# A change to a kernel

A Trainium2 kernel in raw Bass. Each change is traced through the code before it is run; then its result is given, and at the end why.

## The inputs

From the reference program:

~~~python
kernel_name = 'mk_prb_d1_jaxref_r4_d58d8e'
_drawn_inputs = setup_inputs
def setup_inputs(seed: int=0):
    np.random.seed(seed)
    _w = jnp.asarray
    def _L0_attn_setup():
        import jax, jax.numpy as jnp
        import numpy as np
        D_MODEL = 256
        N_HEADS = 16
        D_HEAD = D_MODEL // N_HEADS
        SEQ = 1024
        BATCH = 1
        key = jax.random.key(seed)
        kx, kq, kk, kv, ko = jax.random.split(key, 5)
        scale = (1.0 / D_MODEL) ** 0.5
        return {'x': jax.random.normal(kx, (BATCH, SEQ, D_MODEL), dtype=jnp.float32), 'W_Q': jax.random.normal(kq, (D_MODEL, D_MODEL), dtype=jnp.float32) * scale, 'W_K': jax.random.normal(kk, (D_MODEL, D_MODEL), dtype=jnp.float32) * scale, 'W_V': jax.random.normal(kv, (D_MODEL, D_MODEL), dtype=jnp.float32) * scale, 'W_o': jax.random.normal(ko, (D_MODEL, D_MODEL), dtype=jnp.float32) * scale}
    _L0_attn_in = _L0_attn_setup()
    def _L0_ffn_setup():
        import jax, jax.numpy as jnp
        import numpy as np
        E = 16
        F_C = 2.0
        D = 256
        I = 4 * D
        IS = 2 * D
        B, S = (4, 256)
        key = jax.random.key(seed)
        ks = jax.random.split(key, 8)
        w = 0.02
        return {'hidden_states': jax.random.normal(ks[0], (B, S, D), dtype=jnp.float32), 'gate_w': jax.random.normal(ks[1], (E, D), dtype=jnp.float32) * w, 'Wg': jax.random.normal(ks[2], (E, I, D), dtype=jnp.float32) * w, 'Wu': jax.random.normal(ks[3], (E, I, D), dtype=jnp.float32) * w, 'Wd': jax.random.normal(ks[4], (E, D, I), dtype=jnp.float32) * w, 'Sg': jax.random.normal(ks[5], (IS, D), dtype=jnp.float32) * w, 'Su': jax.random.normal(ks[6], (IS, D), dtype=jnp.float32) * w, 'Sd': jax.random.normal(ks[7], (D, IS), dtype=jnp.float32) * w}
    _L0_ffn_in = _L0_ffn_setup()
    _d = {'L0_attn_x': _L0_attn_in['x'], 'L0_attn_W_Q': _L0_attn_in['W_Q'], 'L0_attn_W_K': _L0_attn_in['W_K'], 'L0_attn_W_V': _L0_attn_in['W_V'], 'L0_attn_W_o': _L0_attn_in['W_o'], 'L0_ffn_gate_w': _L0_ffn_in['gate_w'], 'L0_ffn_Wg': _L0_ffn_in['Wg'], 'L0_ffn_Wu': _L0_ffn_in['Wu'], 'L0_ffn_Wd': _L0_ffn_in['Wd'], 'L0_ffn_Sg': _L0_ffn_in['Sg'], 'L0_ffn_Su': _L0_ffn_in['Su'], 'L0_ffn_Sd': _L0_ffn_in['Sd']}
    _x0 = _d['L0_attn_x']
    _d['L0_attn_x'] = jax.random.normal(jax.random.fold_in(jax.random.key(seed), 1), (1, 4096, 256), dtype=_x0.dtype)
    del _x0
    return _d
def setup_inputs(seed=0):
    import zlib
    import numpy as np
    out = dict(_drawn_inputs(seed))
    spreads = {}
    factors = {'L0_ffn_gate_w': 8.0,
     'L0_ffn_Wg': 8.0,
     'L0_ffn_Wu': 8.0,
     'L0_ffn_Wd': 8.0,
     'L0_attn_W_Q': 8.0,
     'L0_attn_W_K': 8.0,
     'L0_attn_W_V': 8.0,
     'L0_attn_W_o': 8.0,
     'L0_ffn_Sg': 8.0,
     'L0_ffn_Su': 8.0,
     'L0_ffn_Sd': 8.0}
    for name, (base, spread) in spreads.items():
        noise = np.random.default_rng([zlib.crc32(name.encode()), seed]).standard_normal(out[name].shape)
        drawn = base * np.exp(spread * noise) if base else spread * noise
        out[name] = jnp.asarray(drawn.astype(out[name].dtype))
    for name, factor in factors.items():
        out[name] = (out[name] * factor).astype(out[name].dtype)
    return out
~~~

## The kernel

This version passes the check below. Parts that the changes do not touch are left out, as marked.

~~~python
import concourse.bass as bass
from concourse import mybir
from contextlib import ExitStack
F32 = mybir.dt.float32
F32R = mybir.dt.float32r
BF16 = mybir.dt.bfloat16
I32 = mybir.dt.int32
U32 = mybir.dt.uint32
ACT = mybir.ActivationFunctionType
ALU = mybir.AluOpType
AX = mybir.AxisListType
P = 128
T = 4096
# ... lines 14 to 17 left out
E = 16
CAP = 2 * T // E
IE = 4 * D
IS = 2 * D
NT = T // P
GT = 512
NG = T // GT
TG = GT // P
VW = 32
VD = DH + 1
HG = 4
# ... lines 29 to 40 left out
    def sb(self, name, shape, dt=F32):
        return self.ctx.enter_context(self.nc.sbuf_tensor(name, shape, dt))
    def bank(self, name, dt=F32, n=1):
        return self.ctx.enter_context(self.nc.psum_tensor(name, [P, 512 * n], dt))
    def sem(self, name):
        return self.ctx.enter_context(self.nc.semaphore(name))
class Chain:
    def __init__(self, eng, sem, per=0, i=0):
        self.eng, self.sem, self.n, self.first = eng, sem, 0, (i * per if per else 0)
        self.per = per
    def __call__(self, ins):
        self.n += 1
        ins.then_inc(self.sem, 1)
        self.eng.wait_ge(self.sem, self.first + self.n)
    def done(self):
        assert not self.per or self.n == self.per, self.n
def wait_alone(k, eng, sem, value):
    eng.wait_ge(sem, value)
    eng.sem_inc(k.s_alone[eng.engine], 1)
def constants(nc, k):
    k.identf = k.sb("identf", [P, P])
    k.half = [k.sb(f"half{n}", [P, P], BF16) for n in range(2)]
    k.before = k.sb("before", [P, P], BF16)
    k.onesf = k.sb("onesf", [P, P])
    k.onesb = k.sb("onesb", [P, P], BF16)
# ... lines 66 to 68 left out
    with nc.Block() as block:
        @block.gpsimd
        def _(eng):
# ... lines 72 to 79 left out
            ]:
                eng.affine_select(out=buf[:, :], in_=buf[:, :], pattern=[[st, P]], compare_op=op, fill=fill,
                                  base=base, channel_multiplier=ch).then_inc(s, 1)
            for i in range(2):
                rows = slice(i * HALF, (i + 1) * HALF)
                eng.wait_ge(s, len(fills) + 2 + 6 * i)
                for n in range(2):
# ... lines 87 to 90 left out
                    ]:
                        eng.affine_select(out=buf[rows, :], in_=buf[rows, :], pattern=[[st, P]], compare_op=op,
                                          fill=fill, base=ch * n * HALF, channel_multiplier=ch).then_inc(s, 1)
def project(nc, k, x, wq, wk, wv, gate, shared):
    ctx = ExitStack()
    c = Core(nc, ctx)
    with ctx:
# ... lines 98 to 104 left out
        ST = c.sb("p_st", [P, TG, 6])
# ... lines 106 to 128 left out
        with nc.Block() as block:
            @block.sync
            def _(eng):
# ... lines 132 to 167 left out
                eng.wait_ge(k.soft.s_dq, 16)
# ... lines 169 to 174 left out
            def _(eng):
                eng.dma_start(k.ones.rearrange("r (p n) -> (r p) n", n=P), k.onesf[0:2 * T // P, :]).then_inc(s_shd, 16)
# ... lines 177 to 180 left out
            def _(eng):
                ch = Chain(eng, s_dve)
# ... lines 183 to 188 left out
                def norm(i, s):
# ... lines 190 to 200 left out
                    eng.tensor_scalar(VE[:, :], MV[:, :, 1], EPS, None, ALU.add).then_inc(s_ve, 1)
# ... lines 202 to 227 left out
                def rest(i, s):
                    g = 2 * i + s
                    for m in range(4):
                        eng.wait_ge(s_hi, 4 * g + m + 1)
                        eng.scalar_tensor_tensor(out=PTS[s][:, m, 1, :], in0=pQ[m][:, :],
                                                 scalar=0.25 if m < 2 else 1.0,
                                                 in1=PTS[s][:, m, 0, :].bitcast(F32), op0=ALU.mult,
                                                 op1=ALU.subtract).then_inc(s_lo, 1)
                for s in range(2):
                    eng.sem_inc(s_vst[s], 16)
# ... lines 238 to 253 left out
            def _(eng):
                for s in range(2):
                    eng.sem_inc(s_pst[s], 64)
                    eng.sem_inc(s_xst[s], 16)
# ... lines 258 to 286 left out
            def _(eng):
                eng.sem_inc(s_xs, 2)
                eng.sem_inc(s_vev, 2)
                eng.sem_inc(s_lo, 4)
# ... lines 291 to 322 left out
class Scores:
    def __init__(self, k):
        self.k = k
        k.TH = k.sb("r_th", [P, E], I32)
        k.BIT = k.sb("r_bit", [P, E], I32)
        k.CAND = k.sb("r_cand", [P, E], I32)
        k.GE = k.sb("r_ge", [P, E, NT], BF16)
        k.CN = k.sb("r_cn", [P, E])
        k.MK = k.sb("r_mk", [P, E], I32)
        k.RUN = k.sb("r_run", [P, E, NT])
        k.IOTA = k.sb("r_iota", [P, 32])
        k.PCOL = k.sb("r_pcol", [P, 1])
        k.TROW = k.sb("r_trow", [P, NT])
# ... lines 336 to 341 stand in the diff
            k.sem(f"r_{n}") for n in ("d", "lg", "exp", "dq", "sst", "io"))
    def gpsimd(self, eng):
        k = self.k
        eng.iota(k.IOTA[:, :], [[1, 32]], base=0, channel_multiplier=0, allow_small_or_imprecise_dtypes=True)
        eng.iota(k.PCOL[:, :], [[1, 1]], base=0, channel_multiplier=1, allow_small_or_imprecise_dtypes=True)
        eng.iota(k.TROW[:, :], [[P, NT]], base=0, channel_multiplier=0, allow_small_or_imprecise_dtypes=True)
        eng.memset(k.ZB[:, :], 0.0)
        eng.memset(k.RUN[:, :, :], 1.0).then_inc(self.s_io, 1)
        eng.wait_ge(self.s_io, 1)
        eng.memset(k.RUN[:, :, 0:1], 0.0)
    def scalar(self, eng):
        eng.wait_ge(self.s_lg, 1)
        eng.activation(self.k.SC[:, :, :], self.k.SC[:, :, :], ACT.Exp).then_inc(self.s_exp, 1)
    def sync(self, eng):
        eng.wait_ge(self.s_st, 1)
        eng.dma_start(self.k.table.rearrange("(t p) w -> p t w", p=P)[:, :, D:TW],
                      self.ST[:, :, :]).then_inc(self.s_dq, 16)
    def vector(self, eng):
        k, MX, ST, SC = self.k, self.MX, self.ST, self.k.SC
        ch = Chain(eng, self.s_d)
        by_t = SC[:, :, :].rearrange("p e t -> p t e")
        wide = MX[:, None, :].to_broadcast([P, E, NT])
        ch(eng.tensor_reduce(MX[:, :], by_t, AX.X, ALU.max))
        eng.tensor_tensor(SC[:, :, :], SC[:, :, :], wide, ALU.subtract).then_inc(self.s_lg, 1)
        eng.wait_ge(self.s_exp, 1)
        ch(eng.tensor_reduce(MX[:, :], by_t, AX.X, ALU.add))
        ch(eng.reciprocal(MX[:, :], MX[:, :]))
        ch(eng.tensor_tensor(SC[:, :, :], SC[:, :, :], wide, ALU.mult))
        eng.tensor_copy(ST[:, :, :], by_t).then_inc(self.s_st, 1)
        ch(eng.memset(k.TH[:, :], 0))
        ch(eng.memset(k.BIT[:, :], 1 << 30))
        count(eng, k, ch)
def count(eng, k, step):
    step(eng.tensor_tensor(k.CAND[:, :], k.TH[:, :], k.BIT[:, :], ALU.bitwise_or))
    step(eng.tensor_tensor(k.GE[:, :, :], k.SC[:, :, :],
                           k.CAND[:, :, None].bitcast(F32).to_broadcast([P, E, NT]), ALU.is_ge))
    eng.tensor_reduce(k.CN[:, :], k.GE[:, :, :], AX.X, ALU.add).then_inc(k.s_cn, 1)
    step(eng.tensor_scalar(k.BIT[:, :], k.BIT[:, :], 1, None, ALU.logical_shift_right))
class Tokens:
# ... lines 381 to 391 left out
    def weights(self, eng, e, s, wgu, wd):
        for buf, v in zip((wgu[:, 0, :, :], wgu[:, 1, :, :], wd[:, :, :]), self.views):
# ... lines 394 to 396 left out
    def gather(self, eng, i, s):
        wait_alone(self.k, eng, self.s_ig[s], 16 * i + 16)
        for t in range(TG):
            eng.indirect_dma_start(out=self.XG[s][t][:, :], out_offset=None, in_=self.k.table[:, :],
                                   in_offset=bass.IndirectOffsetOnAxis(ap=self.IG[s][:, t:t + 1], axis=0)
                                   ).then_inc(self.s_g[s], 16)
# ... lines 403 to 465 stand in the diff
                          ALU.mult).then_inc(self.s_oh, 1)
    def rows_pe(self, eng, t, s, acc):
        eng.wait_ge(self.s_oh, t + 1)
        for q in range(E // 4):
            last = eng.matmul(acc[:, q * P:(q + 1) * P],
                              self.OHI[s][:, 4 * q:4 * q + 4, :, :].rearrange("p e a b -> p (e a b)"),
                              self.OLO[s][:, 4 * q:4 * q + 4, :].rearrange("p e l -> p (e l)"),
                              start=False, stop=False, skip_group_check=True)
        last.then_inc(self.s_ohf, 1)
    def close_pe(self, eng, acc):
        k = self.k
        eng.matmul(acc[:, :], k.ZB[:, 0:P], k.ZB[:, :], start=False, stop=True,
                   skip_group_check=True).then_inc(self.s_acc, 1)
    def turn_pe(self, eng, acc):
        eng.wait_ge(self.s_idf, 1)
        v = self.IDF[:, :].rearrange("p (q m) -> p q m", m=P)
        for f in range(4):
            for a in range(2):
                col = 32 * f + 16 * a
                last = eng.matmul(acc[0:16, f * P:(f + 1) * P], self.k.identf[:, col:col + 16],
                                  v[:, :, f * 32:(f + 1) * 32], start=a == 0, stop=a == 1)
        last.then_inc(self.s_fin, 1)
    def close_dve(self, eng, acc):
        eng.wait_ge(self.s_acc, 1)
        eng.tensor_copy(self.IDF[:, :], acc[:, :]).then_inc(self.s_idf, 1)
    def turn_dve(self, eng, acc):
        eng.wait_ge(self.s_fin, 1)
        eng.tensor_copy(self.IDU[:, :].rearrange("h (q f l) -> h q f l", q=E // 4, l=32),
                        acc[0:16, :].rearrange("h (f q l) -> h q f l", f=4, l=32)).then_inc(self.s_ids, 1)
# ... lines 495 to 499 left out
def attend(nc, k, shared):
# ... lines 501 to 504 left out
    NKB = T // P
    BANKS, HEADS, SLOTS, PBUF = 4, 3, 8, 3
    TILES = [(g, j) for g in range(NHG) for j in (range(NQ) if g % 2 == 0 else range(NQ - 1, -1, -1))]
    LAST = len(TILES) - 1
# ... lines 509 to 511 left out
    BLOCK = [(t, b) for t in range(len(TILES)) for b in range(BLOCKS[t])]
    with ctx:
        KT = [c.sb(f"a_k{n}", [HALF + KM, 2, T], F32R) for n in range(2)]
        QT = [c.sb(f"a_q{n}", [HALF + KM, 2, GT], F32R) for n in range(SLOTS)]
        V = [c.sb(f"a_v{n}", [P, NKB, HG * VD + VW - VD]) for n in range(2)]
# ... lines 517 to 525 left out
        pO = c.bank("a_po")
# ... lines 527 to 529 left out
        s_one, s_pad, s_mb, s_mf, s_nm, s_sp = (c.sem(f"a_{n}") for n in ("one", "pad", "mb", "mf", "snm", "sp"))
        s_st, s_ex, s_pv, s_ev, s_rd = (c.sem(f"a_{n}") for n in ("st", "ex", "pv", "ev", "srd"))
# ... lines 532 to 537 stand in the diff
        def columns(t, r, kc):
            return GT if kc < TILES[t][1] else (r + 1) * P
# ... lines 540 to 546 left out
        UNITS = [units(t) for t in range(LAST + 1)]
# ... lines 548 to 551 left out
            t, b = BLOCK[blk]
            return b >= NB * TILES[t][1]
# ... lines 554 to 559 stand in the diff
            for blk in range(ALL):
                both = 2 * (GT - skipped(blk)) <= GT
                todo.append([("score", blk, heads, i) for heads in ([(0, 1)] if both else [(0,), (1,)]) for i in range(2)])
            out, issued, blk, pv, col = [], {}, 0, 0, skipped(0)
            while pv < ALL:
                items, pieces, room = [], [], CHUNK
                while blk < ALL and len(items) < HEADS and (blk < pv + PBUF):
                    items.append((blk, len(todo[blk]) - 1))
# ... lines 568 to 572 left out
                while pv < ALL and pv in issued and (room > 0 or short):
# ... lines 574 to 576 left out
                    pieces.append((pv, col, end))
# ... lines 578 to 587 left out
                out.append((items, pieces))
            return out
        WINDOWS = windows()
        BEGIN = {BLOCK[blk][0]: n for n, (items, _) in reversed(list(enumerate(WINDOWS))) for blk, _ in items}
        OVER = {BLOCK[blk][0]: n for n, (_, pieces) in enumerate(WINDOWS) for blk, _, end in pieces}
        def plan():
            n = len(WINDOWS)
# ... lines 595 to 600 stand in the diff
                      for items, pieces in WINDOWS]
            at = [sum(length[:w]) for w in range(n + 1)]
            due = [BEGIN[t] - SPAN for t in range(LAST + 1)]
            first = [u for t in range(LAST + 1) if due[t] <= 0 for u in UNITS[t] + [("max", t)]]
            rest = [u for t in range(LAST + 1) if due[t] > 0 for u in UNITS[t] + [("max", t)]]
            goals = []
            for t in range(LAST + 1):
                if due[t] > 0:
                    done = sum(cost(u) for u in rest if u[1] <= t) + sum(cost(u) for ls in others[:due[t]] for u in ls)
                    goals.append((at[due[t]], done))
            lists, done, owed, room = [], 0, 0, 0
            for w in range(n):
                rate = max([(y - done) / (x - at[w]) for x, y in goals if x > at[w]], default=0)
                owed += sum(cost(u) for u in others[w])
# ... lines 615 to 617 left out
                done += paid
                lists.append([])
                while rest and room >= cost(rest[0]) / 2:
                    t = rest[0][1]
                    if t >= SLOTS and w < BEGIN[t - SLOTS + 1] + 5:
# ... lines 623 to 681 left out
        with nc.Block() as block:
            @block.sync
            def _(eng):
# ... lines 685 to 693 left out
                def store_rows(t):
                    g, j = TILES[t]
                    eng.wait_ge(s_mf, BANKS + AT["out", t] + 1)
                    eng.dma_start(av[:, j * NB:(j + 1) * NB, g * HG * DH:(g + 1) * HG * DH],
                                  AN[t % 2][:, :, :]).then_inc(s_as[t % 2], 16)
                def store_max(t):
                    eng.wait_ge(s_mf, BANKS + AT["max", t] + 1)
# ... lines 701 to 706 left out
                for n in range(SLOTS):
                    fetch_q(n)
                    if n == 1:
                        for p in range(2):
                            for i in range(2):
                                eng.dma_start(KT[p][i * HALF + KR:i * HALF + KM, :, :].bitcast(F32),
                                              k.ones[:, None, :].to_broadcast([2, 2, T])).then_inc(s_one, 16)
# ... lines 714 to 735 left out
                for t in range(2):
                    eng.wait_ge(s_as[t], 16 * (LAST + 1) // 2)
# ... lines 738 to 740 left out
                eng.wait_ge(s_one, 64)
# ... lines 742 to 745 left out
            def _(eng):
                for p in range(2):
                    eng.memset(V[p][:, :, HG * VD:], 0.0).then_inc(s_pad, 1)
                soft.gpsimd(eng)
                eng.wait_ge(s_ws, 16 * len(shared))
                for n in range(len(shared)):
                    eng.tensor_copy(k.WSH[n][:, :, 0, :], k.WSH[n][:, :, 1, :].bitcast(F32)).then_inc(s_wh, 1)
                    eng.wait_ge(s_wh, n + 1)
                    eng.tensor_tensor(k.WSH[n][:, :, 1, :], k.WSH[n][:, :, 1, :].bitcast(F32),
                                      k.WSH[n][:, :, 0, :].bitcast(F32), ALU.subtract).then_inc(s_wl, 1)
                    eng.wait_ge(s_wl, n + 1)
            @block.vector
            def _(eng):
                def unit(u, ps):
                    _, t, heads, r, kc, i = u
                    w, mp = columns(t, r, kc), MP[t % 2][:, :, :].rearrange("p (i a r) n -> p i a r n", i=2, r=NB)
                    eng.tensor_reduce(mp[:, i, heads[0]:heads[-1] + 1, r, kc],
                                      ps[:, 0:len(heads) * w].rearrange("p (a n) -> p a n", n=w),
                                      AX.X, ALU.max).then_inc(s_mf, 1)
                    if AT[u] == FINAL[t]:
                        eng.wait_ge(s_mf, BANKS + AT[u] + 1)
                        eng.tensor_reduce(NM[t % 2][:, :], MP[t % 2][:, :, 0:TILES[t][1] + 1], AX.X, ALU.max,
                                          negate=True).then_inc(s_nm, 1)
                def maxima(t, ps):
# ... lines 770 to 774 left out
                    eng.tensor_tensor(nb[:, 1, :], ps[0:HG * NB, 0:P], nb[:, 0, :].bitcast(F32),
                                      ALU.subtract).then_inc(s_mf, 1)
                def bit(n, ps):
                    eng.tensor_scalar(k.MK[:, :], ps[:, 0:E], CAP - 0.5, None, ALU.is_ge).then_inc(s_mf, 1)
# ... lines 779 to 786 stand in the diff
                        eng.wait_ge(s_as[t % 2], 16 * (t // 2))
                    eng.reciprocal(RD[t % 2][:, :, :], v[:, :, :, DH]).then_inc(s_rd, 1)
                    eng.wait_ge(s_rd, t + 1)
                    eng.tensor_tensor(AN[t % 2][:, :, :].rearrange("p b (h d) -> p b h d", h=HG), v[:, :, :, 0:DH],
                                      RD[t % 2][:, :, :, None].to_broadcast([P, NB, HG, DH]),
                                      ALU.mult).then_inc(s_mf, 1)
                for n, u in enumerate(USES):
# ... lines 794 to 796 left out
                        unit(u, ps)
                    elif u[0] == "max":
# ... lines 799 to 804 stand in the diff
            def _(eng):
                for n in range(NQ):
# ... lines 807 to 818 left out
                def rows(t):
                    eng.wait_ge(s_pv, START[t + 1])
                    eng.copy(OT[t % 2][:, :], pO[:, :]).then_inc(s_ev, 1)
                for w, row in enumerate(STREAM):
# ... lines 823 to 825 left out
                    for t in range(LAST + 1):
# ... lines 827 to 829 left out
            def _(eng):
                def unit(u, ps):
# ... lines 832 to 840 left out
                    seen[t].add(kc)
                    w = columns(t, r, kc)
                    tile = slice(i * HALF, i * HALF + KR)
                    for n, a in enumerate(heads):
                        last = eng.matmul(ps[:, n * w:(n + 1) * w], QT[t % SLOTS][tile, a, r * P:(r + 1) * P],
                                          KT[g % 2][tile, a, kc * GT:kc * GT + w], start=n == 0, stop=kc < j,
                                          skip_group_check=True)
                    if kc < j:
                        last.then_inc(s_mb, 1)
                def unit_mask(u):
                    _, t, heads, r, kc, i = u
                    if kc == TILES[t][1]:
                        w, lo = (r + 1) * P, slice(i * HALF, (i + 1) * HALF)
                        for n in range(1, len(heads) + 1):
                            for m in range(2):
                                last = eng.matmul(pM[AT[u] % BANKS][:, n * w - P:n * w], k.half[m][lo, :],
                                                  k.maskqk[m][lo, :], start=False, stop=m == 1, skip_group_check=True)
                        last.then_inc(s_mb, 1)
                def maxima(t, ps):
                    eng.wait_ge(s_nm, t + 1)
                    return eng.transpose(ps[0:HG * NB, 0:P], NM[t % 2][:, :], k.identf[:, :])
# ... lines 862 to 867 stand in the diff
                        last = eng.transpose(ps[:, r * P:(r + 1) * P], OT[t % 2][:, r * P:(r + 1) * P], k.identf[:, :])
                    return last
                def use(u):
                    n = AT[u]
                    ps = pM[n % BANKS]
                    if n >= BANKS:
                        eng.wait_ge(s_mf, n + 1)
                    if u[0] == "unit":
                        unit(u, ps)
                        return
                    if u[0] == "max":
# ... lines 879 to 884 stand in the diff
                def score(u):
# ... lines 886 to 893 left out
                    for m, a in enumerate(heads):
                        last = eng.matmul(ps[:, m * w:(m + 1) * w], KT[TILES[t][0] % 2][tile, a, b * P:(b + 1) * P],
                                          QT[t % SLOTS][tile, a, off:GT], start=m == 0, stop=not diagonal(blk),
                                          skip_group_check=True)
                    if not diagonal(blk):
                        last.then_inc(s_st, 1)
                def score_mask(u):
                    _, blk, heads, i = u
                    if diagonal(blk):
                        ps, w, lo = pS[NTH[u] % HEADS], GT - skipped(blk), slice(i * HALF, (i + 1) * HALF)
                        for m in range(len(heads)):
                            for q in range(2):
                                last = eng.matmul(ps[:, m * w:m * w + P], k.half[q][lo, :], k.maskkq[q][lo, :],
                                                  start=False, stop=q == 1, skip_group_check=True)
                        last.then_inc(s_st, 1)
                def piece(blk, lo, hi):
# ... lines 910 to 913 left out
                    for h in range(HG):
                        last = eng.matmul(pO[h * VW:(h + 1) * VW, lo:hi], V[TILES[t][0] % 2][:, b, h * VD:h * VD + VW],
                                          PR[blk % PBUF][:, h, lo:hi], start=b == lo == 0, stop=b == BLOCKS[t] - 1,
                                          skip_group_check=True)
# ... lines 918 to 920 left out
                eng.sem_inc(s_mf, BANKS)
# ... lines 922 to 925 left out
                eng.wait_ge(s_one, 64)
# ... lines 927 to 943 left out
def low(eng, parts, whole):
    return eng.tensor_tensor(parts[1], whole, parts[0].bitcast(F32), ALU.subtract)
def mix(nc, k, x, wo, sg, su, sd, out):
    ctx = ExitStack()
    c = Core(nc, ctx)
    IC = IS // P
    WG, WU, WD, WO = range(4)
    ROWS = 2
    LISTED = NT // ROWS // IC
    with ctx:
# ... lines 954 to 964 left out
        pI = c.bank("m_pi")
        pG = [c.bank(f"m_pg{n}") for n in range(2)]
# ... lines 967 to 973 stand in the diff
        s_t, s_ah, s_al, s_xh, s_xl = (c.sem(f"m_{n}") for n in ("t", "ah", "al", "xh", "xl"))
# ... lines 975 to 979 left out
        with nc.Block() as block:
            @block.sync
            def _(eng):
# ... lines 983 to 986 left out
                for s in range(2):
                    fetch(s, s)
                    eng.sem_inc(s_out[s], 16)
# ... lines 990 to 992 left out
                for g in range(NG):
                    if g == LISTED:
                        lists.finish_sync(eng)
# ... lines 996 to 1004 left out
            def _(eng):
                for g in range(NG):
                    i, s = g // 2, g % 2
                    eng.wait_ge(s_dn, IC * g + IC)
# ... lines 1009 to 1018 left out
            def _(eng):
                with eng.Fori(0, NG // 2) as i:
                    for s in range(2):
                        g = 2 * i + s
                        for ic in range(IC):
# ... lines 1024 to 1029 left out
                            eng.activation(G[ic % 2][:, :], pG[ic % 2][:, :], ACT.Gelu).then_inc(s_gl, 1)
# ... lines 1031 to 1033 left out
            def _(eng):
                def group(i, s, listed):
                    g = 2 * i + s
                    for ic in range(IC):
                        m = IC * g + ic
                        if not listed and i == LISTED // 2 and s == 0 and ic == 1:
                            lists.close_dve(eng, pI)
                        if not listed and i == LISTED // 2 and s == 0 and ic == 3:
                            lists.turn_dve(eng, pI)
# ... lines 1043 to 1046 left out
                        eng.tensor_tensor(HF[ic % 2][:, :], G[ic % 2][:, :], pU[ic % 2][:, :],
                                          ALU.mult).then_inc(s_h, 1)
                        eng.wait_ge(s_hh, m + 1)
                        low(eng, (HP[ic % 4][:, HIGH, :], HP[ic % 4][:, LOW, :]),
# ... lines 1051 to 1057 stand in the diff
                    for t in range(TG):
# ... lines 1059 to 1065 stand in the diff
                for i in range(LISTED // 2, NG // 2):
                    for s in range(2):
                        group(i, s, False)
            @block.tensor
            def _(eng):
                def product(ps, lhs, rhs, terms, first=True, last=True):
                    n = [(d, a, b) for d in terms for a, b in PAIRS]
                    for q, (d, a, b) in enumerate(n):
                        ins = eng.matmul(ps, lhs(d, a), rhs(d, b), start=first and q == 0,
                                         stop=last and q == len(n) - 1, skip_group_check=True)
                    return ins
                def up(g, s, ic):
                    eng.wait_ge(s_h, IC * g + ic + 1)
                    for w, ps in ((WG, pG), (WU, pU)):
# ... lines 1080 to 1082 left out
                def rows(lhs, rhs, terms, first, last):
                    for t in range(TG):
                        ins = product(pO[t // 2][:, (t % 2) * D:(t % 2 + 1) * D],
                                      lambda d, a: lhs(d, a)[:, t * P:(t + 1) * P], rhs, terms,
                                      first and t % 2 == 0, last)
                    return ins
                eng.sem_inc(s_h, 2)
# ... lines 1090 to 1096 stand in the diff
                    for d in range(DC):
                        eng.wait_ge(s_al, DC * g + d + 1)
                        for t in range(TG):
                            last = eng.transpose(pT[:, t * P:(t + 1) * P], A[s][:, t, d * P:(d + 1) * P],
                                                 k.identf[:, :])
# ... lines 1102 to 1109 stand in the diff
                    rows(lambda d, a: AT[:, d, a, :], lambda d, b: W[WO][:, d, b, :], range(DC), True, False)
                    for ic in range(IC):
                        if ic + 2 < IC:
                            up(g, s, ic + 2)
                        eng.wait_ge(s_hl, IC * g + ic + 1)
                        rows(lambda c_, a: HP[ic % 4][:, a, :], lambda c_, b: W[WD][:, ic, b, :], [ic],
# ... lines 1116 to 1122 stand in the diff
                    for s in range(2):
                        group(i, s, True)
                lists.close_pe(eng, pI)
# ... lines 1126 to 1128 left out
def experts(nc, k, out):
    ctx = ExitStack()
    c = Core(nc, ctx)
    IC = IE // P
    AHEAD = 3
    with ctx:
        WGU = [k.tokens.WGU, c.sb("e_wgu1", [P, 2, DC, IE])]
        WD = [k.tokens.WD, c.sb("e_wd1", [P, IC, D])]
        WGUP = c.sb("e_wgup", [P, IC, 2, 2 * DC, P], F32R)
        WDP = c.sb("e_wdp", [P, IC, 2, D], F32R)
# ... lines 1139 to 1147 left out
        pG = [c.bank(f"e_pg{n}") for n in range(2)]
        pU = [c.bank(f"e_pu{n}") for n in range(2)]
        pO = [c.bank(f"e_po{n}") for n in range(2)]
        s_w = k.tokens.s_w
        s_iy = [c.sem(f"e_siy{s}") for s in range(2)]
        s_t, s_xh, s_xl, s_w4, s_sc, s_add = (c.sem(f"e_{n}") for n in ("t", "sxh", "sxl", "w4", "sc", "add"))
# ... lines 1154 to 1164 left out
        with nc.Block() as block:
            @block.sync
            def _(eng):
# ... lines 1168 to 1174 left out
                with eng.Fori(0, E // 2) as i:
                    for s in range(2):
# ... lines 1177 to 1179 left out
                        wait_alone(k, eng, s_dl, IC * (e + 1))
# ... lines 1181 to 1188 left out
            def _(eng):
                with eng.Fori(0, E // 2) as i:
                    for s in range(2):
# ... lines 1192 to 1197 left out
                        for t in range(TG):
                            eng.indirect_dma_start(out=rows, out_offset=bass.IndirectOffsetOnAxis(
                                ap=IY[s][:, t:t + 1], axis=0), in_=Y[s][t][:, :], in_offset=None,
                                compute_op=ALU.add).then_inc(s_sc, 16)
                        eng.wait_ge(s_sc, 64 * e + 64)
                        eng.sem_inc(s_add, 1)
# ... lines 1204 to 1206 left out
            def _(eng):
# ... lines 1208 to 1226 left out
                with eng.Fori(0, E // 2) as i:
                    for s in range(2):
                        e = 2 * i + s
                        for ic in range(IC):
# ... lines 1231 to 1233 left out
                            eng.activation(G[ic % 2][:, :], pG[ic % 2][:, :], ACT.Gelu).then_inc(s_gl, 1)
# ... lines 1235 to 1242 left out
            def _(eng):
                def low_gate_up(i, s, ic):
                    m = IC * (2 * i + s) + ic
                    eng.wait_ge(s_guh, m + 1)
                    eng.tensor_tensor(WGUP[:, ic, LOW, :, :], gate_up(s, ic), WGUP[:, ic, HIGH, :, :].bitcast(F32),
                                      ALU.subtract).then_inc(s_gul, 1)
                def low_down(i, s, ic):
                    m = IC * (2 * i + s) + ic
                    eng.wait_ge(s_dh, m + 1)
                    eng.tensor_tensor(WDP[:, ic, LOW, :], WD[s][:, ic, :], WDP[:, ic, HIGH, :].bitcast(F32),
                                      ALU.subtract).then_inc(s_dl, 1)
                def tokens(e, s):
                    for d in range(DC):
                        eng.wait_ge(s_xh, DC * e + d + 1)
                        eng.tensor_tensor(XT[s][:, d, LOW, :], pT[d][:, :], XT[s][:, d, HIGH, :].bitcast(F32),
                                          ALU.subtract).then_inc(s_xl, 1)
# ... lines 1259 to 1264 left out
                with eng.Fori(0, E // 2) as i:
                    for s in range(2):
# ... lines 1267 to 1271 left out
                        for ic in range(IC):
                            m = IC * e + ic
                            eng.wait_ge(s_gl, m + 1)
                            eng.tensor_tensor(HF[ic % 2][:, :], G[ic % 2][:, :], pU[ic % 2][:, :],
                                              ALU.mult).then_inc(s_h, 1)
                            low_gate_up(*ahead(i, s, ic))
                            eng.wait_ge(s_hh, m + 1)
                            eng.tensor_tensor(HP[ic % 4][:, LOW, :], HF[ic % 2][:, :],
                                              HP[ic % 4][:, HIGH, :].bitcast(F32), ALU.subtract).then_inc(s_hl, 1)
# ... lines 1281 to 1283 left out
                        eng.wait_ge(s_dn, IC * (e + 1) + IC)
                        eng.wait_ge(s_w4, e + 1)
                        eng.wait_ge(s_add, e + 1)
                        for t in range(TG):
                            eng.tensor_scalar(Y[s][t][:, :], pO[t // 2][:, (t % 2) * D:(t % 2 + 1) * D],
                                              W4[s][:, t:t + 1], None, ALU.mult).then_inc(s_oe, 1)
            @block.tensor
            def _(eng):
# ... lines 1292 to 1319 left out
                eng.sem_inc(s_h, 2)
                eng.sem_inc(s_oe, TG)
                eng.sem_inc(s_xl, DC)
                eng.sem_inc(s_add, 2)
                eng.sem_inc(s_dn, IC)
# ... lines 1325 to 1392 left out
~~~

## The check

Each version is built for the chip and then run in the instruction-level simulator with its race detector on. The run must end, and the outputs must be finite and agree with the reference within bounds. A version can fail by a data race, a semaphore race, a deadlock, NaN or inf, wrong values, a read of memory that it has not written, or a refusal by the build. The simulator fills memory that was never written with NaN and refuses most reads of bytes that still belong to an earlier tile.

## Change 1, to the kernel above

~~~diff
--- before.py
+++ after.py
@@ -336,6 +336,7 @@
         k.ZB = k.sb("r_zb", [P, 512], BF16)
         k.s_cn = k.sem("r_scn")
         k.s_bis = k.sem("r_bis")
+        k.s_slot, k.s_msk = k.sem("r_slot"), k.sem("r_msk")
         self.MX = k.sb("r_mx", [P, NT])
         self.ST = k.sb("r_st", [P, NT, E])
         self.s_d, self.s_lg, self.s_exp, self.s_dq, self.s_st, self.s_io = (
@@ -403,63 +404,24 @@
 class Lists:
     def __init__(self, c, k):
         self.k = k
-        self.ABV = c.sb("l_abv", [P, E, NT], BF16)
-        self.EQU = c.sb("l_equ", [P, E, NT], BF16)
-        self.N = c.sb("l_n", [P, E])
-        self.SA = c.sb("l_sa", [P, E, NT])
-        self.SE = c.sb("l_se", [P, E, NT])
-        self.SLI = c.sb("l_sli", [P, E, NT], I32)
-        self.HII = c.sb("l_hii", [P, E, NT], I32)
-        self.LOI = c.sb("l_loi", [P, E, NT], I32)
-        self.HI = c.sb("l_hi", [P, E, NT])
-        self.LO = c.sb("l_lo", [P, E, NT])
-        self.OHI = [c.sb(f"l_ohi{s}", [P, E, 2, 16], BF16) for s in range(2)]
-        self.ONE = [c.sb(f"l_one{s}", [P, E, 16], BF16) for s in range(2)]
-        self.OLO = [c.sb(f"l_olo{s}", [P, E, 32], BF16) for s in range(2)]
+        self.OHI = [c.sb(f"l_ohi{s}", [P, E, 2, 16], BF16) for s in range(4)]
+        self.ONE = [c.sb(f"l_one{s}", [P, E, 16], BF16) for s in range(4)]
+        self.OLO = [c.sb(f"l_olo{s}", [P, E, 32], BF16) for s in range(4)]
         self.IDF = c.sb("l_idf", [P, 512])
         self.IDU = c.sb("l_idu", [16, E * 32], U32)
-        self.s_d, self.s_msk, self.s_pre, self.s_slot, self.s_one, self.s_oh, self.s_ohf = (
-            c.sem(f"l_{n}") for n in ("d", "msk", "pre", "slot", "sone", "oh", "ohf"))
+        self.s_one, self.s_oh, self.s_ohf = (c.sem(f"l_{n}") for n in ("sone", "oh", "ohf"))
         self.s_acc, self.s_idf, self.s_fin, self.s_ids, self.s_dq = (
             c.sem(f"l_{n}") for n in ("acc", "sidf", "fin", "ids", "dq"))
-    def slots_dve(self, eng, banks):
-        k, flat = self.k, lambda b: b[:, :, :].rearrange("p e t -> p (e t)")
-        ch = Chain(eng, self.s_d)
-        th = k.TH[:, :, None].bitcast(F32).to_broadcast([P, E, NT])
-        eng.tensor_tensor(self.ABV[:, :, :], k.SC[:, :, :], th, ALU.is_gt).then_inc(self.s_msk, 1)
-        eng.tensor_tensor(self.EQU[:, :, :], k.SC[:, :, :], th, ALU.is_equal).then_inc(self.s_msk, 1)
-        eng.wait_ge(self.s_pre, 1)
-        for S, tot in ((self.SA, banks[0]), (self.SE, banks[2])):
-            ch(eng.tensor_tensor_scan(flat(S), flat(k.RUN), tot[:, :], 0.0, ALU.mult, ALU.add))
-        ch(eng.tensor_copy(self.N[:, :], self.SA[:, :, NT - 1]))
-        for S, tot, loc in ((self.SA, *banks[0:2]), (self.SE, *banks[2:4])):
-            ch(eng.tensor_tensor(flat(S), flat(S), tot[:, :], ALU.subtract))
-            ch(eng.tensor_tensor(flat(S), flat(S), loc[:, :], ALU.add))
-        ch(eng.tensor_tensor(self.SE[:, :, :], self.SE[:, :, :],
-                             self.N[:, :, None].to_broadcast([P, E, NT]), ALU.add))
-        for S, M in ((self.SA, self.ABV), (self.SE, self.EQU)):
-            ch(eng.scalar_tensor_tensor(flat(S), flat(S), -float(T), flat(M), ALU.add, ALU.mult))
-        ch(eng.scalar_tensor_tensor(flat(self.SLI), flat(self.SA), float(T), flat(self.SE), ALU.add, ALU.add))
-        ch(eng.tensor_scalar(flat(self.HII), flat(self.SLI), 5, None, ALU.logical_shift_right))
-        ch(eng.tensor_scalar(flat(self.LOI), flat(self.SLI), 31, None, ALU.bitwise_and))
-        ch(eng.tensor_copy(flat(self.HI), flat(self.HII)))
-        ch(eng.tensor_copy(flat(self.LO), flat(self.LOI)))
-        eng.sem_inc(self.s_slot, 1)
-        eng.sem_inc(self.s_ohf, 2)
-    def slots_pe(self, eng, banks, acc):
-        k, flat = self.k, lambda b: b[:, :, :].rearrange("p e t -> p (e t)")
-        for n, (ps, w, m) in enumerate(zip(banks, (k.onesb, k.before) * 2, (self.ABV,) * 2 + (self.EQU,) * 2)):
-            eng.wait_ge(self.s_msk, n // 2 + 1)
-            last = eng.matmul(ps[:, :], w[:, :], flat(m), start=True, stop=True)
-        last.then_inc(self.s_pre, 1)
-        eng.matmul(acc[:, :], k.ZB[:, 0:P], k.ZB[:, :], start=True, stop=False, skip_group_check=True)
+    def open_pe(self, eng, acc):
+        eng.sem_inc(self.s_ohf, 4)
+        eng.matmul(acc[:, :], self.k.ZB[:, 0:P], self.k.ZB[:, :], start=True, stop=False, skip_group_check=True)
     def rows_dve(self, eng, t, s):
         k = self.k
         eng.wait_ge(self.s_ohf, t + 1)
         eng.tensor_tensor(self.ONE[s][:, :, :], k.IOTA[:, None, 0:16].to_broadcast([P, E, 16]),
-                          self.HI[:, :, bass.ds(t, 1)].to_broadcast([P, E, 16]), ALU.is_equal).then_inc(self.s_one, 1)
+                          k.RUN[:, :, bass.ds(t, 1)].to_broadcast([P, E, 16]), ALU.is_equal).then_inc(self.s_one, 1)
         eng.tensor_tensor(self.OLO[s][:, :, :], k.IOTA[:, None, :].to_broadcast([P, E, 32]),
-                          self.LO[:, :, bass.ds(t, 1)].to_broadcast([P, E, 32]), ALU.is_equal)
+                          k.SC[:, :, bass.ds(t, 1)].to_broadcast([P, E, 32]), ALU.is_equal)
         eng.wait_ge(self.s_one, t + 1)
         eng.tensor_scalar(self.OHI[s][:, :, 0, :], self.ONE[s][:, :, :], k.PCOL[:, 0:1], None, ALU.mult)
         eng.tensor_scalar(self.OHI[s][:, :, 1, :], self.ONE[s][:, :, :], k.TROW[:, bass.ds(t, 1)], None,
@@ -532,6 +494,14 @@
         s_as = [c.sem(f"a_as{n}") for n in range(2)]
         s_ws, s_wh, s_wl = (c.sem(f"a_{n}") for n in ("sws", "wh", "wl"))
         soft = k.soft
+        def flat(b):
+            return b.rearrange("p e t -> p (e t)")
+        FREE = V[0][:, :, :].rearrange("p b w -> p (b w)")
+        SA, SE = FREE[:, 0:E * NT], FREE[:, E * NT:2 * E * NT]
+        SLI, HII, LOI = (FREE[:, n * E * NT:(n + 1) * E * NT].bitcast(I32) for n in (2, 3, 4))
+        ABV = k.GE[:, :, :]
+        EQU = soft.ST[:, :, :].rearrange("p t e -> p (t e)").bitcast(BF16)[:, 0:E * NT].rearrange("p (e t) -> p e t", t=NT)
+        SLOT_STEPS = [0, 3, 4, 6]
         SPAN = 5
         BITS = 32
         CHUNK = 3 * P
@@ -554,6 +524,8 @@
         def cost(u):
             if u[0] == "unit":
                 return len(u[2]) * columns(u[1], u[3], u[4]) + 62
+            if u[0] == "slot":
+                return (2000, 600, 2000, 4800)[u[1]]
             return {"max": 700, "out": 900, "bit": 2000}[u[0]]
         def windows():
             todo = []
@@ -595,6 +567,8 @@
             others = [[] for _ in range(n)]
             for t in range(LAST):
                 others[OVER[t] + 1].append(("out", t))
+            for m in range(4):
+                others[BEGIN[LAST] - 44 + 4 * m].append(("slot", m))
             for b in range(BITS):
                 others[BEGIN[LAST] - 50 - 4 * (BITS - b)].append(("bit", b))
             length = [100 + sum(60 + GT - skipped(blk) for blk, _ in items) / 2 + sum(2 * (y - x) for _, x, y in pieces)
@@ -779,8 +753,36 @@
                     eng.wait_ge(s_mf, BANKS + AT["bit", n] + 1)
                     step = Chain(eng, k.s_bis, 4, n)
                     step(eng.copy_predicated(k.TH[:, :], k.MK[:, :], k.CAND[:, :]))
-                    count(eng, k, step)
-                    step.done()
+                    if n < BITS - 1:
+                        count(eng, k, step)
+                        step.done()
+                    else:
+                        th = k.TH[:, :, None].bitcast(F32).to_broadcast([P, E, NT])
+                        eng.tensor_tensor(ABV, k.SC[:, :, :], th, ALU.is_gt).then_inc(k.s_msk, 1)
+                        eng.tensor_tensor(EQU, k.SC[:, :, :], th, ALU.is_equal).then_inc(k.s_msk, 1)
+                def slot(n, ps):
+                    step = Chain(eng, k.s_slot)
+                    step.n = SLOT_STEPS[n]
+                    S = (SA, SE)[n // 2]
+                    if n % 2 == 0:
+                        step(eng.tensor_tensor_scan(S, flat(k.RUN[:, :, :]), ps[:, :], 0.0, ALU.mult, ALU.add))
+                        if n == 0:
+                            step(eng.tensor_copy(k.CN[:, :], S.rearrange("p (e t) -> p e t", t=NT)[:, :, NT - 1]))
+                        step(eng.tensor_tensor(S, S, ps[:, :], ALU.subtract))
+                    else:
+                        step(eng.tensor_tensor(S, S, ps[:, :], ALU.add))
+                    eng.sem_inc(s_mf, 1)
+                    if n == 3:
+                        step(eng.tensor_tensor(SE.rearrange("p (e t) -> p e t", t=NT),
+                                               SE.rearrange("p (e t) -> p e t", t=NT),
+                                               k.CN[:, :, None].to_broadcast([P, E, NT]), ALU.add))
+                        for V_, M in ((SA, ABV), (SE, EQU)):
+                            step(eng.scalar_tensor_tensor(V_, V_, -float(T), flat(M), ALU.add, ALU.mult))
+                        step(eng.scalar_tensor_tensor(SLI, SA, float(T), SE, ALU.add, ALU.add))
+                        step(eng.tensor_scalar(HII, SLI, 5, None, ALU.logical_shift_right))
+                        step(eng.tensor_scalar(LOI, SLI, 31, None, ALU.bitwise_and))
+                        step(eng.tensor_copy(flat(k.RUN[:, :, :]), HII))
+                        step(eng.tensor_copy(flat(k.SC[:, :, :]), LOI))
                 def rows(t, ps):
                     v = ps[:, :].rearrange("p (b h w) -> p b h w", b=NB, w=VW)
                     if t > 1:
@@ -799,6 +801,8 @@
                         maxima(u[1], ps)
                     elif u[0] == "bit":
                         bit(u[1], ps)
+                    elif u[0] == "slot":
+                        slot(u[1], ps)
                     else:
                         rows(u[1], ps)
             @block.scalar
@@ -862,6 +866,10 @@
                 def bit(n, ps):
                     eng.wait_ge(k.s_cn, n + 1)
                     return eng.matmul(ps[:, 0:E], k.onesf[:, :], k.CN[:, :], start=True, stop=True)
+                def slot(n, ps):
+                    eng.wait_ge(k.s_msk, n // 2 + 1)
+                    return eng.matmul(ps[:, :], (k.onesb, k.before)[n % 2][:, :], flat((ABV, EQU)[n // 2]),
+                                      start=True, stop=True)
                 def rows(t, ps):
                     eng.wait_ge(s_ev, t + 1)
                     for r in range(NB):
@@ -879,6 +887,8 @@
                         last = maxima(u[1], ps)
                     elif u[0] == "bit":
                         last = bit(u[1], ps)
+                    elif u[0] == "slot":
+                        last = slot(u[1], ps)
                     else:
                         last = rows(u[1], ps)
                     last.then_inc(s_mb, 1)
@@ -967,7 +977,6 @@
         pU = [c.bank(f"m_pu{n}") for n in range(2)]
         pO = [c.bank(f"m_po{n}") for n in range(2)]
         lists = Lists(c, k)
-        sums = [pG[1], pU[1], *pO]
         s_in = [c.sem(f"m_in{s}") for s in range(2)]
         s_xin = [c.sem(f"m_xin{s}") for s in range(2)]
         s_out = [c.sem(f"m_out{s}") for s in range(2)]
@@ -1051,7 +1060,7 @@
                             HF[ic % 2][:, :]).then_inc(s_hl, 1)
                         if listed:
                             for r in range(ROWS):
-                                lists.rows_dve(eng, ROWS * m + r, r)
+                                lists.rows_dve(eng, ROWS * m + r, (ROWS * ic + r) % 4)
                     eng.wait_ge(s_dn, IC * (g + 1) + 2 * IC)
                     eng.wait_ge(s_in[s], 32 * i + 32)
                     eng.wait_ge(s_out[s], 16 * i + 16)
@@ -1059,7 +1068,6 @@
                         eng.tensor_tensor(O[s][:, t, :], X[s][:, t, :],
                                           pO[t // 2][:, (t % 2) * D:(t % 2 + 1) * D],
                                           ALU.add).then_inc(s_oe, 1)
-                lists.slots_dve(eng, sums)
                 with eng.Fori(0, LISTED // 2) as i:
                     for s in range(2):
                         group(i, s, True)
@@ -1090,7 +1098,7 @@
                 eng.sem_inc(s_oe, TG)
                 eng.sem_inc(s_al, 1)
                 eng.sem_inc(s_dn, 2 * IC)
-                lists.slots_pe(eng, sums, pI)
+                lists.open_pe(eng, pI)
                 def group(i, s, listed):
                     g = 2 * i + s
                     eng.wait_ge(s_in[s], 32 * i + 32)
@@ -1102,8 +1110,6 @@
                         last.then_inc(s_t, 1)
                         if d == 0:
                             eng.wait_ge(s_xl, g + 1)
-                        if d == 1:
-                            eng.wait_ge(lists.s_slot, 1)
                         up(g, s, d)
                     eng.wait_ge(s_al, DC * (g + 1) + 1)
                     eng.wait_ge(s_oe, TG * g + TG)
@@ -1116,7 +1122,7 @@
                              False, ic == IC - 1).then_inc(s_dn, 1)
                         if listed:
                             for r in range(ROWS):
-                                lists.rows_pe(eng, ROWS * (IC * g + ic) + r, r, pI)
+                                lists.rows_pe(eng, ROWS * (IC * g + ic) + r, (ROWS * ic + r) % 4, pI)
                         elif i == LISTED // 2 and s == 0 and ic == 1:
                             lists.turn_pe(eng, pI)
                 with eng.Fori(0, LISTED // 2) as i:
~~~

### Trace

1. Inventory, in diff order.
- `Scores.__init__`: adds semaphores `k.s_slot` and `k.s_msk`.
- `Lists`: drops ten SBUF buffers and four semaphores. `OHI`, `ONE` and `OLO` go from 2 to 4 slots. `slots_dve` and `slots_pe` go, and `open_pe` replaces them. `rows_dve` reads `k.RUN` and `k.SC` in place of `HI` and `LO`.
- `attend`, names: `SA`, `SE`, `SLI`, `HII`, `LOI` over `V[0]`; `ABV` over `k.GE`; `EQU` over `soft.ST`; `SLOT_STEPS`.
- `cost` and `plan`: four "slot" uses at windows `BEGIN[LAST] - 44 + 4 * m`.
- Vector: the last bit makes the masks, and new `slot(n, ps)` scans and combines.
- Tensor: new `slot` matmuls into a `pM` bank.
- `mix`: `sums`, `slots_dve` and the `s_slot` wait go; the row slot becomes `(ROWS * ic + r) % 4`.

2. Do the aliases over `V[0]` fit? A row of `V[0]` is 32 * (4*17 + 32 - 17) = 32 * 83 = 2656 fp32 elements. Five pieces of E*NT = 512 end at 2560, so they fit. int32 and fp32 have equal width, so the bitcast keeps the indices.

3. Is `V[0]` dead by the slots? `V[TILES[t][0] % 2]` uses `V[0]` for even groups. With 16 heads and `HG = 4` the last group is 3, an odd one, which runs j = 7 down to 0. Its blocks number 4 * (8+7+...+1) = 144, of which the last tile has 4. A window moves about three quarters of a block (`HEADS` 3 items against 4 per block, `CHUNK` 384 of 512). 44 windows are then about 33 blocks, well inside group 3. The tensor queue has issued every `V[0]` matmul before the slot matmul, and the Trainium skill's TensorE page states that MATMULs complete in program order. The vector engine presumably waits on `s_mb` for that use in left-out lines 794-796. The pad memset carries `s_pad`; its consumer's wait is left out.

4. `EQU` over `soft.ST`: 512 fp32 become 1024 bf16, of which 512 are taken. Does the DMA in `Scores.sync` still read ST? `project` prints `eng.wait_ge(k.soft.s_dq, 16)` on its sync queue, and 16 is the DMA's full completion count. That transfer ends inside `project`, ahead of `attend`.

5. Last bit. `count` now runs once at first and 31 times for n = 0..30, so `s_cn` reaches 32. The tensor side waits for `n + 1`, at most 32 for n = 31. `Chain(eng, k.s_bis, 4, n)` at n = 31 starts at 124 and waits for 125 after `copy_predicated`. `step.done()` is skipped there, so its assertion is not met with n = 1. `ABV` overwrites `k.GE` after the last reduce, whose `s_cn` the bit-31 matmul awaited and whose `s_mf` turn the vector engine follows. The counts agree.

6. Slot counters. Slot 0 takes three steps (scan, copy, subtract), giving 3. Slot 1 takes one, giving 4. Slot 2 takes two, giving 6. Slot 3 starts at 6. `SLOT_STEPS = [0, 3, 4, 6]` matches. Each `eng.sem_inc(s_mf, 1)` follows a chain wait for the last PSUM read, so the bank is released only after completion. Each instruction has one PSUM input at most. `s_msk` reaches 2, and the tensor waits are 1, 1, 2, 2. Bit 31 sits at window -54 and slot 0 at -44, so the producer is issued first.

7. `k.CN` is rewritten in slot 0. Its last tensor reader is the bit-31 matmul, which completed before the vector engine computed `MK` for bit 31. Slot 3 reads it after chained steps.

8. Next operand: `flat(k.RUN[:, :, :])` in slot 0's scan. Who writes RUN, and where? The writer is `Scores.gpsimd`: `eng.memset(k.RUN[:, :, :], 1.0).then_inc(self.s_io, 1)`, then `eng.wait_ge(self.s_io, 1)`, then `eng.memset(k.RUN[:, :, 0:1], 0.0)` with no increment. It is called by `soft.gpsimd(eng)` inside the GpSimd body of `attend`'s block, after the two `s_pad` memsets. Before the change the first reader was `slots_dve` in `mix`, a later block, so the end of the `attend` block lay between. Now writer and reader are in the same block on different engines.

9. Does anything in the block order them? Directly: `s_io` has one increment, on the first memset, and its only printed wait is GpSimd's own. Even a wait on it by the vector engine would not cover the second memset. Through the tensor engine: `s_pad` is raised before `soft.gpsimd`, so it carries nothing about RUN. Through the later GpSimd work: `s_wh` and `s_wl` are raised after the memsets, but their printed waits are GpSimd's own. The slot path on the vector engine leans on `s_mb`, `s_msk` and `s_slot`, raised by tensor or vector work. None passes through GpSimd after the RUN memsets. Left-out lines might hold a wait on `s_wl`, yet nothing printed suggests one, and the diff adds none.

10. Consequence by hand. In slot 0 the vector engine reads all 512 RUN elements, `[:, :, 0]` among them. The unsignalled memset writes those same column-0 elements. In time the memset falls near the start of `attend` and the scan many windows later, so simulated values would probably be right. The Trainium skill's overview states that engines synchronise only through semaphores, and elapsed time is not an order. Slot 3's `tensor_copy(flat(k.RUN...), HII)` adds a write against the same unordered memsets. A race detector has an unordered GpSimd write and vector read on RUN.

11. Could the other constants hide a similar gap? `k.onesb` and `k.before` come from `constants`, an earlier block. `k.ZB`, `IOTA`, `PCOL` and `TROW` are read only in `mix`. RUN alone moved across the boundary.

12. `mix`. `open_pe` gives `s_ohf` 4 credits. For t = 0..3 the wait is 1..4, met at once. At t = 4 the wait is 5, met after row 0's matmuls, which free slot 0. t = 8g + 2ic + r modulo 4 equals (2ic + r) % 4, so slots agree on both engines. At t = 31 the wait is 32, that is 28 rows done, slot 3 again. The removed `s_slot` wait protected the `sums` banks, which are no longer used before the groups. `SC` and `RUN` are both fp32 and hold LOI and HII from slot 3, written before the block ends.

13. Weighing. Capacity, aliases, counts, PSUM turns and the rotating rows all hold on the printed lines. The one fault is RUN: written by GpSimd inside `attend`, with the column-0 memset signalling nobody, and now read and overwritten by the vector engine in that same block. It does not depend on the schedule, since no semaphore path exists in the printed code. Forecast: a data race on `r_run`, reported at slot 0's scan. The remaining doubt is a wait in left-out lines.

Verdict before the run: it fails with a data race (chance of passing: 12 in 100).

### Result

The version failed with a data race.

~~~text
RaceCondition: Single-core race (core 0)
READ(r_run) without proper synchronization with prior op WRITE(r_run) which is Pool instruction #42, but this READ is only synchronized with Pool instructions through #36.
Prior Instruction I-1688 :  PL Memset out=[dt.float32@r_run_set:[[512, 128], [1, 512]]] mode=Const constant=1065353216  update:S[r_io]++1
Current Instruction I-6651 : DVE TensorScalarPtr wait:S[a_mb]>=2201 out=[dt.float32@a_v0_set:[[2656, 128], [1, 512]]] in=[dt.float32@r_run_set:[[512, 128], [1, 512]], 0, dt.float32@a_pm0_set:[[512, 128], [1, 512]]] op0=AluOpType.mult reverse0=False op1=AluOpType.add reverse1=False apply_transpose=False is_tensor_scalar_addr=False is_scalar_tensor_tensor=True is_tensor_tensor_scan=True negate_second_output=False  update:S[r_slot]++1
~~~

## Trying a fix

Steps 8 to 10 found this fault. I-6651 is slot 0's scan on `r_run`, synchronised with Pool only through #36; I-1688, #42, is the 1.0 memset carrying `S[r_io]++1`. The column-0 memset needs its own increment, and the scan must wait for both.

~~~diff
--- before.py
+++ after.py
@@ -350,5 +350,5 @@
         eng.memset(k.RUN[:, :, :], 1.0).then_inc(self.s_io, 1)
         eng.wait_ge(self.s_io, 1)
-        eng.memset(k.RUN[:, :, 0:1], 0.0)
+        eng.memset(k.RUN[:, :, 0:1], 0.0).then_inc(self.s_io, 1)
     def scalar(self, eng):
         eng.wait_ge(self.s_lg, 1)
@@ -764,4 +764,6 @@
                     step = Chain(eng, k.s_slot)
                     step.n = SLOT_STEPS[n]
+                    if n == 0:
+                        eng.wait_ge(soft.s_io, 2)
                     S = (SA, SE)[n // 2]
                     if n % 2 == 0:
~~~

The wait for 2 counts both RUN memsets, so the scan and slot 3's later overwrite follow them. GpSimd's wait for 1 stays safe, because the second increment is ordered after it. Neither memset depends on vector work, so no deadlock arises. The remaining risk is a fault this one hid, most likely the scan's write over `V[0]`, which rests on left-out scheduling and waits; the printed counts and orders favour a pass. Chance of passing: 85 in 100.

The patched version passed the check.

The pass confirms that both RUN memsets are now ordered before the scan and that the feared second fault over `V[0]` does not show in the check; the patched version was not run on a chip. The patch cures the fault and keeps all of change 1. Only slot 0's Vector work waits, and later slots follow on that queue. The other unsignalled constants are read in `mix`, after the block's end, so no other printed place needs mending.

## Why change 1 failed

The deciding rule is in the Trainium skill's overview: the engines run in parallel and synchronise only through semaphores. Before change 1, the end of the `attend` block stood between the writes of RUN and its first reader, `slots_dve` in `mix`.

The missing order is real on a chip too. Whether stale RUN would ever be read there is unclear, since the memsets are issued early and the scan many windows later (not run).

The trace in hindsight. The forecast was right. Steps 8 and 9 decided it: the writer and the moved reader share a block, and neither `s_io` nor `s_pad` carries the memsets to Vector. The message also settles step 9's doubt about a left-out wait on `s_wl`: no wait ahead of the scan covers the memsets. Step 13 stresses "the column-0 memset signalling nobody"; the pair reported is the whole-RUN memset, which steps 8 and 9 also covered.

Steps 2, 5, 6 and 12 hold in their counts: 2560 of 2656 elements, `s_cn` at 32, bit 31's wait at 125, slot steps 3, 4, 6, and 28 finished rows at t = 31.

Step 3 rested on left-out group and block counts, an estimated window rate and an unseen `s_mb` wait. The message shows that `a_mb` wait, and the patched version's pass brought no fault over `V[0]`.

To carry over. When a reader moves into the block where another engine writes its constant, the old block boundary no longer orders them: find a path of semaphore waits, direct or through other engines, that leads from the completion of every one of those writes to the reader.
